# Cross-attention start-up reordered: weight splits, first two batches' projections, PSUM slots, a clock-warming job and the sync engine's load order

A Trainium2 kernel in raw Bass, reviewed for correctness before it was run.

## The reference

~~~python
import numpy as np
import jax
import jax.numpy as jnp
def _softmax(x, axis=-1):
    return jax.nn.softmax(x, axis=axis)
def _gelu(x):
    return jax.nn.gelu(x, approximate=True)
def _silu(x):
    return jax.nn.silu(x)
def _sigmoid(x):
    return jax.nn.sigmoid(x)
def _layernorm(x, axis=-1, eps=1e-05):
    m = jnp.mean(x, axis=axis, keepdims=True)
    v = jnp.var(x, axis=axis, keepdims=True)
    return (x - m) / jnp.sqrt(v + eps)
def _scatter_add(tgt, idx, src, axis=0):
    return tgt.at[idx].add(src)
def _segment_sum(src, seg, n):
    return jax.ops.segment_sum(src, seg, n)
kernel_name = 'mk_xattn_ffn_d1_seqx_r4_f78b94'
def setup_inputs(seed: int=0):
    np.random.seed(seed)
    _w = jnp.asarray
    def _rec_inputs():
        import jax
        import jax.numpy as jnp
        _rk = jax.random.key(seed)
        x = 7.22e-05 + 1 * jax.random.normal(jax.random.fold_in(_rk, 1), (4, 512, 256), jnp.float32)
        _lenS = 512 - jax.random.randint(jax.random.fold_in(_rk, 7), (4,), 0, max(1, 512 // 4) + 1, jnp.int32)
        _lenS2 = 1024 - jax.random.randint(jax.random.fold_in(_rk, 8), (4,), 0, max(1, 1024 // 4) + 1, jnp.int32)
        _ctx_1024P = jax.random.normal(jax.random.fold_in(_rk, 11), (4, 16, 256), jnp.float32)
        _ctx_1024c = jax.random.dirichlet(jax.random.fold_in(_rk, 511), 0.3 * jnp.ones((16,), jnp.float32), (4, 1024))
        _ctx_1024t = jnp.einsum('bsk,bkd->bsd', _ctx_1024c, _ctx_1024P)
        _ctx_1024t = _ctx_1024t * jax.lax.rsqrt(jnp.mean(jnp.square(_ctx_1024t)) + 1e-12) * 0.953939
        ctx_1024 = 4.13588e-05 + 0.999923 * (_ctx_1024t + 0.3 * jax.random.normal(jax.random.fold_in(_rk, 611), (4, 1024, 256), jnp.float32))
        _validS = jnp.arange(512)[None, :] < _lenS[:, None]
        _validS2 = jnp.arange(1024)[None, :] < _lenS2[:, None]
        _causal = jnp.tril(jnp.ones((512, 512), dtype=bool))
        mask_BxS2_ik0 = jnp.where(jnp.broadcast_to(_validS2[:, :], (4, 1024)), 0, 1).astype(jnp.int32)
        return (x, ctx_1024, mask_BxS2_ik0)
    x, ctx_1024, mask_BxS2_ik0 = _rec_inputs()
    def _L0_xattn_setup():
        import jax, jax.numpy as jnp
        import numpy as np
        B, S, D, H = (4, 512, 256, 16)
        DK = D // H
        def _rope(x):
            s, d = (x.shape[-2], x.shape[-1])
            inv_freq = 1.0 / 10000.0 ** (jnp.arange(0, d, 2, dtype=jnp.float32) / d)
            angles = jnp.arange(s, dtype=jnp.float32)[:, None] * inv_freq[None, :]
            ang = jnp.repeat(angles, 2, axis=-1)
            cos, sin = (jnp.cos(ang), jnp.sin(ang))
            xp = x.reshape(*x.shape[:-1], d // 2, 2)
            rot = jnp.stack((-xp[..., 1], xp[..., 0]), axis=-1).reshape(x.shape)
            return x * cos + rot * sin
        key = jax.random.key(seed)
        ks = jax.random.split(key, 8)
        scale = 1.0 / np.sqrt(D)
        return {'q': jax.random.normal(ks[0], (B, S, D), dtype=jnp.float32), 'k': jax.random.normal(ks[1], (B, S, D), dtype=jnp.float32), 'v': jax.random.normal(ks[2], (B, S, D), dtype=jnp.float32), 'mask': jax.random.randint(ks[3], (B, S), 0, 2, dtype=jnp.int32), 'w_q': jax.random.normal(ks[4], (D, D), dtype=jnp.float32) * scale, 'w_k': jax.random.normal(ks[5], (D, D), dtype=jnp.float32) * scale, 'w_v': jax.random.normal(ks[6], (D, D), dtype=jnp.float32) * scale, 'w_o': jax.random.normal(ks[7], (D, D), dtype=jnp.float32) * scale}
    _L0_xattn_all = _L0_xattn_setup()
    _L0_xattn_in = {k: v for k, v in _L0_xattn_all.items() if k in ('w_q', 'w_k', 'w_v', 'w_o')}
    del _L0_xattn_all
    def _L0_ffn_setup():
        import jax, jax.numpy as jnp
        import numpy as np
        EPS = 1e-05
        NUM_HEADS = 16
        NUM_KV_HEADS = 4
        NUM_EXPERTS = 8
        TOP_K = 2
        def _layernorm(x, w, b):
            mu = jnp.mean(x, axis=-1, keepdims=True)
            var = jnp.mean((x - mu) ** 2, axis=-1, keepdims=True)
            return (x - mu) * jax.lax.rsqrt(var + EPS) * w + b
        key = jax.random.key(seed)
        ks = jax.random.split(key, 8)
        S, B, H = (256, 4, 256)
        F = 512
        hd = H // NUM_HEADS
        qkv_out = (NUM_HEADS + 2 * NUM_KV_HEADS) * hd
        w_scale = 0.02
        return {'hidden_states': jax.random.normal(ks[0], (S, B, H), jnp.float32), 'ln1_weight': jnp.ones((H,), jnp.float32), 'ln1_bias': jnp.zeros((H,), jnp.float32), 'ln2_weight': jnp.ones((H,), jnp.float32), 'ln2_bias': jnp.zeros((H,), jnp.float32), 'qkv_weight': jax.random.normal(ks[1], (qkv_out, H), jnp.float32) * w_scale, 'proj_weight': jax.random.normal(ks[2], (H, H), jnp.float32) * w_scale, 'router_weight': jax.random.normal(ks[3], (NUM_EXPERTS, H), jnp.float32) * w_scale, 'moe_w1': jax.random.normal(ks[4], (NUM_EXPERTS, H, F), jnp.float32) * w_scale, 'moe_w2': jax.random.normal(ks[5], (NUM_EXPERTS, F, H), jnp.float32) * w_scale}
    _L0_ffn_all = _L0_ffn_setup()
    _L0_ffn_in = {k: v for k, v in _L0_ffn_all.items() if k in ('ln1_weight', 'ln1_bias', 'ln2_weight', 'ln2_bias', 'qkv_weight', 'proj_weight', 'router_weight', 'moe_w1', 'moe_w2')}
    del _L0_ffn_all
    return {'x': x, 'ctx_1024': ctx_1024, 'mask_BxS2_ik0': mask_BxS2_ik0, 'L0_xattn_w_q': _L0_xattn_in['w_q'], 'L0_xattn_w_k': _L0_xattn_in['w_k'], 'L0_xattn_w_v': _L0_xattn_in['w_v'], 'L0_xattn_w_o': _L0_xattn_in['w_o'], 'L0_ffn_ln1_weight': _L0_ffn_in['ln1_weight'], 'L0_ffn_ln1_bias': _L0_ffn_in['ln1_bias'], 'L0_ffn_ln2_weight': _L0_ffn_in['ln2_weight'], 'L0_ffn_ln2_bias': _L0_ffn_in['ln2_bias'], 'L0_ffn_qkv_weight': _L0_ffn_in['qkv_weight'], 'L0_ffn_proj_weight': _L0_ffn_in['proj_weight'], 'L0_ffn_router_weight': _L0_ffn_in['router_weight'], 'L0_ffn_moe_w1': _L0_ffn_in['moe_w1'], 'L0_ffn_moe_w2': _L0_ffn_in['moe_w2']}
def reference(x, ctx_1024, mask_BxS2_ik0, L0_xattn_w_q, L0_xattn_w_k, L0_xattn_w_v, L0_xattn_w_o, L0_ffn_ln1_weight, L0_ffn_ln1_bias, L0_ffn_ln2_weight, L0_ffn_ln2_bias, L0_ffn_qkv_weight, L0_ffn_proj_weight, L0_ffn_router_weight, L0_ffn_moe_w1, L0_ffn_moe_w2):
    import jax
    import jax.numpy as jnp
    def _L0_xattn_ref(q, k, v, mask, w_q, w_k, w_v, w_o):
        import jax, jax.numpy as jnp
        import numpy as np
        B, S, D, H = (4, 512, 256, 16)
        DK = D // H
        def _rope(x):
            s, d = (x.shape[-2], x.shape[-1])
            inv_freq = 1.0 / 10000.0 ** (jnp.arange(0, d, 2, dtype=jnp.float32) / d)
            angles = jnp.arange(s, dtype=jnp.float32)[:, None] * inv_freq[None, :]
            ang = jnp.repeat(angles, 2, axis=-1)
            cos, sin = (jnp.cos(ang), jnp.sin(ang))
            xp = x.reshape(*x.shape[:-1], d // 2, 2)
            rot = jnp.stack((-xp[..., 1], xp[..., 0]), axis=-1).reshape(x.shape)
            return x * cos + rot * sin
        def split_heads(x):
            b, s, _ = x.shape
            return x.reshape(b, s, H, DK).transpose(0, 2, 1, 3)
        query = split_heads(q @ w_q.T)
        key_ = split_heads(k @ w_k.T)
        value = split_heads(v @ w_v.T)
        query = _rope(query)
        key_ = _rope(key_)
        scores = jnp.einsum('bhqd,bhkd->bhqk', query, key_) / np.sqrt(DK)
        scores = jnp.where(mask[:, None, None, :] == 0, -10000.0, scores)
        attn = jax.nn.softmax(scores, axis=-1)
        x = jnp.einsum('bhqk,bhkd->bhqd', attn, value)
        x = x.transpose(0, 2, 1, 3).reshape(q.shape[0], -1, H * DK)
        return x @ w_o.T
    def _L0_ffn_ref(hidden_states, ln1_weight, ln1_bias, ln2_weight, ln2_bias, qkv_weight, proj_weight, router_weight, moe_w1, moe_w2):
        import jax, jax.numpy as jnp
        import numpy as np
        EPS = 1e-05
        NUM_HEADS = 16
        NUM_KV_HEADS = 4
        NUM_EXPERTS = 8
        TOP_K = 2
        def _layernorm(x, w, b):
            mu = jnp.mean(x, axis=-1, keepdims=True)
            var = jnp.mean((x - mu) ** 2, axis=-1, keepdims=True)
            return (x - mu) * jax.lax.rsqrt(var + EPS) * w + b
        S, B, H = hidden_states.shape
        hd = H // NUM_HEADS
        rep = NUM_HEADS // NUM_KV_HEADS
        scale = 1.0 / hd ** 0.5
        ln1_out = _layernorm(hidden_states, ln1_weight, ln1_bias)
        qkv = jnp.einsum('sbh,oh->sbo', ln1_out, qkv_weight)
        q = qkv[..., :NUM_HEADS * hd].reshape(S, B, NUM_HEADS, hd)
        k = qkv[..., NUM_HEADS * hd:(NUM_HEADS + NUM_KV_HEADS) * hd].reshape(S, B, NUM_KV_HEADS, hd)
        v = qkv[..., (NUM_HEADS + NUM_KV_HEADS) * hd:].reshape(S, B, NUM_KV_HEADS, hd)
        k = jnp.repeat(k, rep, axis=2)
        v = jnp.repeat(v, rep, axis=2)
        scores = jnp.einsum('sbhd,tbhd->bhst', q, k) * scale
        causal = jnp.tril(jnp.ones((S, S), bool))
        scores = jnp.where(causal, scores, jnp.finfo(scores.dtype).min)
        probs = jax.nn.softmax(scores, axis=-1)
        attn = jnp.einsum('bhst,tbhd->sbhd', probs, v).reshape(S, B, H)
        proj_out = jnp.einsum('sbh,oh->sbo', attn, proj_weight)
        hidden_after_attn = hidden_states + proj_out
        ln2_out = _layernorm(hidden_after_attn, ln2_weight, ln2_bias)
        x = ln2_out.reshape(-1, H)
        logits = jnp.einsum('th,eh->te', x, router_weight)
        gate = jax.nn.softmax(logits, axis=-1)
        top_probs, top_idx = jax.lax.top_k(gate, TOP_K)
        h_mid = jax.nn.gelu(jnp.einsum('th,ehf->etf', x, moe_w1))
        expert_out = jnp.einsum('etf,efh->eth', h_mid, moe_w2)
        e_ids = jnp.arange(NUM_EXPERTS)[:, None, None]
        weights = jnp.sum(jnp.where(top_idx[None] == e_ids, top_probs[None], 0.0), axis=-1)
        moe_out = jnp.einsum('eth,et->th', expert_out, weights).reshape(S, B, H)
        return hidden_after_attn + moe_out
    x = x + _L0_xattn_ref(_layernorm(x, axis=-1), ctx_1024, ctx_1024, mask_BxS2_ik0, L0_xattn_w_q, L0_xattn_w_k, L0_xattn_w_v, L0_xattn_w_o)
    x = x + _L0_ffn_ref(_layernorm(x, axis=-1), L0_ffn_ln1_weight, L0_ffn_ln1_bias, L0_ffn_ln2_weight, L0_ffn_ln2_bias, L0_ffn_qkv_weight, L0_ffn_proj_weight, L0_ffn_router_weight, L0_ffn_moe_w1, L0_ffn_moe_w2)
    return x
_drawn_inputs = setup_inputs
def setup_inputs(seed=0):
    import zlib
    import numpy as np
    out = dict(_drawn_inputs(seed))
    spreads = {'L0_ffn_ln1_weight': (1.0, 0.6),
     'L0_ffn_ln1_bias': (0.0, 0.8),
     'L0_ffn_ln2_weight': (1.0, 0.6),
     'L0_ffn_ln2_bias': (0.0, 0.8)}
    factors = {'L0_ffn_router_weight': 6.762, 'L0_ffn_moe_w1': 6.035, 'L0_ffn_moe_w2': 5.846}
    for name, (base, spread) in spreads.items():
        noise = np.random.default_rng([zlib.crc32(name.encode()), seed]).standard_normal(out[name].shape)
        drawn = base * np.exp(spread * noise) if base else spread * noise
        out[name] = jnp.asarray(drawn.astype(out[name].dtype))
    for name, factor in factors.items():
        out[name] = (out[name] * factor).astype(out[name].dtype)
    return out
~~~

## The kernel before

This version passed the check below.

Parts that the change does not touch are left out, as marked.

~~~python
import numpy as np
import collections
import concourse.bass as bass
from concourse import mybir
from contextlib import ExitStack
F32 = mybir.dt.float32
F32R = mybir.dt.float32r
BF16 = mybir.dt.bfloat16
I32 = mybir.dt.int32
U32 = mybir.dt.uint32
ALU = mybir.AluOpType
ACT = mybir.ActivationFunctionType
AX = mybir.AxisListType
P = 128
B, SQ, SK, D = 4, 512, 1024, 256
H, DK = 16, 16
KC = D // P
QT, KT = SQ // P, SK // P
NT = B * QT
EPS = 1e-5
MASKED = -10000.0
PAIRS = 4
UNITS = 2 * B
QUADS = 2 * UNITS
GROUPS = QUADS * KT
R_MASK = 3 * DK
R_MAX = R_MASK + 1
R_ALL = R_MAX + 2
HALF = 64
AHEAD = 4
LEAD = 3
PLAN = [(18, (26, 27, 28, 30), (), (3, 12), (9, 10, 11, 14, 16, 17, 18, 19), ()),
        (None, (), (4, 5, 6, 7, 9, 10, 11, 12), (7, 16), (18, 19, 20, 22, 23, 24, 25, 27), (13, 14, 15, 16)),
        (-6, (3, 4, 6, 7), (13, 14, 15, 16, 17, 18, 19, 20), (), (), (8, 10, 11, 12)),
        (None, (), (), (), (), (8, 10, 11, 12))]
def final(order, *begin):
    return next(j for j in reversed(order) if j[:len(begin)] == begin)
def attention_order():
    def maxes(quad):
        return [("max", quad, hp, qt, kh) for hp in range(2) for qt in range(QT) for kh in range(2)] + [("nm", quad), ("mxt", quad)]
    before = [("rate", 0), ("xn", 0), ("w", "q"), ("c", 0, 1), ("w", "k"), ("mask", 0), ("xT", 0), ("k", 0, 1, 0), ("k", 0, 1, 1), ("rope", 0, 1), ("c", 0, 0),
              ("q", 0, 0), ("q", 0, 1), ("rope", 0, 2), ("k", 0, 0, 0), ("k", 0, 0, 1), ("rope", 0, 0), ("w", "v"), ("w", "o")]
    before += [("v", 0, g, n) for g in range(2) for n in range(2)]
    before += [("rate", 1), ("c", 1, 0), ("c", 1, 1)] + [("xn", 1, n) for n in range(QT)]
    keys, vals = [[(kind, 1, n // 4, n // 2 % 2, n % 2) for n in range(8)] for kind in "kv"]
    first = [("max", 0, hp, qt, kh) for kh in (1, 0) for hp in range(2) for qt in range(QT)]
    for n, j in enumerate(first):
        before += [j] + (keys + vals)[n:n + 1] * (n < 12) + [("rope", 1, 0)] * (n == 3) + [("rope", 1, 1)] * (n == 7) + [("xT", 1)] * (n == 7)
    before += [("nm", 0), vals[4], vals[5], ("mxt", 0)] + maxes(1)[:2] + vals[6:] + maxes(1)[2:AHEAD]
    timed = []
    for b in range(B):
        g, t = 32 * b, b + 1
        x, q, v, c, k, o = PLAN[b]
        if b == 0:
            timed += [(n + 2.2, ("q", 1, n // 2, n % 2)) for n in range(4)] + [(5.5, ("rope", 1, 2))]
        if x is not None:
            r = 2 if b == 0 else t
            timed += [(g + x + n, ("xn", r, n)) for n in range(QT)] + [(g + x + 6.2, ("xT", r))]
            timed += [(g + at + 0.2, ("q", r, n // 2, n % 2)) for n, at in enumerate(q)] + [(g + q[-1] + 0.5, ("rope", r, 2))]
        timed += [(g + at + 0.2, ("v", t, n // 4, n // 2 % 2, n % 2)) for n, at in enumerate(v)]
        if k:
            timed += [(g + at + 0.5, ("c", t + 1, n)) for n, at in enumerate(c)]
            timed += [(g + at + 0.2, ("k", t + 1, n // 4, n // 2 % 2, n % 2)) for n, at in enumerate(k)] + [(g + k[4 * n + 3] + 0.5, ("rope", t + 1, n)) for n in range(2)]
        if b > 0:
            timed += [(g + 2.2, ("oT", b - 1))] + [(g + at + 0.2, ("oP", b - 1, n // 2, n % 2)) for n, at in enumerate(o)]
    for quad in range(QUADS - 1):
        timed.append((8 * quad + 9.1, ("out", quad)))
    timed += [(GROUPS - 12.8, ("oT0", B - 1)), (GROUPS - 9.5, ("oP0", B - 1))]
    for quad in range(1, QUADS):
        first, last = max(8 * (quad - 1) - LEAD, 0), 8 * quad - LEAD
        todo = maxes(quad)[AHEAD if quad == 1 else 0:]
# ... lines 72 to 74 left out
    def steps_of(g):
# ... lines 76 to 79 left out
        steps = [("score", 4 * g)] + [("job", j) for j in tops[:1]] + [("score", 4 * g + 1)] + [("weigh", g - 1)] * (g > 0)
        steps += [("score", 4 * g + 2)] + [("job", j) for j in tops[1:2]] + [("score", 4 * g + 3)]
        return steps + [("job", j) for j in tops[2:] + rest]
    steps = [steps_of(g) for g in range(GROUPS)]
    after = [("moments", 0), ("warm", GROUPS), ("out", QUADS - 1), ("warm", GROUPS + 1), ("oT1", B - 1), ("warm", GROUPS + 2), ("oP1", B - 1, 0), ("tile0", 0), ("oP1", B - 1, 1), ("warm", GROUPS + 3)]
    after += [("root0", 0), ("again0", 0), ("root0", 1), ("rates0", 0)]
    order = before + [j for now in steps for what, j in now if what == "job"] + after
    index = {j: n for n, j in enumerate(order)}
    assert len(index) == len(order)
    for b in range(1, B):
        assert index[("xT", b - 1)] < index[("xn", b, 0)] and index[final(order, "q", b - 1)] < index[("xT", b)]
        assert all(index[final(order, "v", b - 1, g)] < index[("c", b, g)] for g in range(2))
        assert b < 2 or index[final(order, "oP", b - 2)] < index.get(("oT", b - 1), index.get(("oT0", b - 1)))
    return order, index, before, steps, after
SEAM = {GROUPS: 4, GROUPS + 1: 7, GROUPS + 2: 4, GROUPS + 3: 8}
FILL = 684
FILL_AT = range(5, 62)
def cross_attention(nc, ctx, io, xt, wide, narrow, values, ident, mv1, rates, split_dram, list_dram):
    order, index, before, group_steps, after = attention_order()
    def sb(name, shape, dt=F32):
        return ctx.enter_context(nc.sbuf_tensor(name, shape, dt))
    def sem(name):
        return ctx.enter_context(nc.semaphore(name))
    rate1, rate2, shift1, shift2 = rates
    w_hi = {w: sb(f"w{w}_hi", [P, KC, D], F32R) for w in "qkvo"}
    w_lo = {w: sb(f"w{w}_lo", [P, KC, D], F32R) for w in "qkvo"}
    tab = sb("tab", [P, 2, 2, 512])
    keep = [sb(f"keep{i}", [P, 512]) for i in range(2)]
    stats = sb("stats", [P, NT, 6])
    mv = sb("mv", [P, NT, 2])
# ... lines 110 to 127 left out
    NP = 8
# ... lines 129 to 140 left out
    q_dram = nc.dram_tensor("q_pieces", [B, 3, 2, P, SQ], F32, kind="Internal").ap()
    k_dram = nc.dram_tensor("k_pieces", [B, R_MAX, H, SK], F32, kind="Internal").ap()
# ... lines 143 to 151 left out
    split_in, split_out = [[sem(f"split_{n}{i}") for i in range(3)] for n in ("in", "out")]
    maxrow_in = [sem(f"maxrow_in{i}") for i in range(2)]
    turned_out = [sem(f"turned_out{i}") for i in range(3)]
    values_prepared, filled = sem("values_prepared"), sem("filled")
    var_set, std_set, shift_set = sem("var_set"), sem("std_set"), sem("shift_set")
    dve_step, pool_step = sem("dve_step"), sem("pool_step")
    pe_done, dve_done, act_done, pool_done = sem("pe_done"), sem("dve_done"), sem("act_done"), sem("pool_done")
    score_ready, exp_done, pv_done, outT_set = sem("score_ready"), sem("exp_done"), sem("pv_done"), sem("outT_set")
    BY_DVE = {("rope", 0, 2), ("rope", 0, 0)}
    def turned_by_dve(j):
        return ("rope", j[1], 2 if j[0] == "q" else j[2]) in BY_DVE
    def on_pe(j):
        return j[0] in ("xT", "q", "k", "v", "max", "mxt", "out", "oT", "oT0", "oT1", "oP", "oP0", "oP1", "warm")
    def on_act(j):
        return j[0] in ("w", "xT", "v", "mxt", "oT", "oT0", "oT1", "root0") or j[0] == "xn" and j[1] > 0 or (j[0] in ("q", "k") and not turned_by_dve(j))
    def lo_by_pool(j):
        return j[0] == "c" and j[1] > 0 or j in (("w", "v"), ("w", "o"))
    def on_dve(j):
        return j[0] in ("xT", "max", "nm", "out", "oT", "oT0", "oT1", "oP", "oP1", "moments", "tile0", "again0", "rates0") or j in (("xn", 0),) or j in (("c", 0, 0), ("c", 0, 1)) or j in BY_DVE or (j[0] in ("q", "k") and turned_by_dve(j)) or (j[0] == "w" and not lo_by_pool(j))
    def on_pool(j):
        return lo_by_pool(j) or (j[0] == "rope" and j not in BY_DVE)
    def counted(mine):
        n, out = 0, {}
        for j in order:
            if mine(j):
                n += 1
                out[j] = n
        return out
    pe_no, act_no, dve_no, pool_no = counted(on_pe), counted(on_act), counted(on_dve), counted(on_pool)
    def in_ring(j):
        return j[0] in ("q", "k", "v", "mxt", "score", "oP") or j[0] == "out" and j[1] < QUADS - 1
    def emptied_by_act(j):
        return j[0] in ("v", "mxt") or j[0] in ("q", "k") and not turned_by_dve(j)
    ring = [j for j in before if in_ring(j)]
    for now in group_steps:
        ring += [("score", j) if what == "score" else j for what, j in now if what == "score" or what == "job" and in_ring(j)]
    ring_no = {j: n for n, j in enumerate(ring)}
    wide_slot, wide_before, held = {}, {}, None
    for j in order:
        if j[0] == "pair" or on_pe(j) and not in_ring(j) and j[0] != "warm":
            if j[0] == "oP1":
                wide_slot[j], wide_before[j] = held, None
                continue
            n = len(wide_slot) % 2 if held is None else 1 - held
            wide_slot[j] = n
            wide_before[j] = next((i for i in reversed(list(wide_slot)[:-1]) if wide_slot[i] == n), None)
            if j[0] == "oP0":
                held = n
    def by_pe(j):
        return pe_done, pe_no[j]
    def by_act(j):
        return act_done, act_no[j]
    def by_dve(j):
        return dve_done, dve_no[j]
    def by_pool(j):
        return pool_done, pool_no[j]
    def by_splitter(j):
        return by_pool(j) if lo_by_pool(j) else by_dve(j)
    def by_turner(j):
        return by_dve(j) if j in BY_DVE else by_pool(j)
    def last_of(*begin):
        return final(order, *begin)
    def pieces_of(j):
# ... lines 215 to 236 left out
    in_sets = [j for j in blocks if j != ("rope", 0, 2)]
    def set_of(b, part):
        return 2 if (b, part) == (0, 2) else in_sets.index(("rope", b, part)) % 2
    def sets_stored(j):
# ... lines 241 to 251 left out
    def _(sp):
        def load_x(b):
            sp.dma_start(xt[:, QT * b:QT * b + QT, :],
                         io["x"][SQ * b:SQ * b + SQ, :].rearrange("(t p) d -> p t d", p=P)).then_inc(x_in[b], 16)
        def load_context(b, g):
            n = c_blocks.index((b, g))
            if n > 0:
                sp.wait_ge(*by_splitter(("c", *c_blocks[n - 1])))
            sp.dma_start(craw[:, :, :], io["ctxT"][:, SK * b + 512 * g:SK * b + 512 * g + 512].rearrange("(k p) t -> p k t", p=P)).then_inc(c_in, 16)
        def load_keep(b, g):
            n = k_blocks.index(("rope", b, g))
            if n >= 2:
                sp.wait_ge(*by_turner(k_blocks[n - 2]))
            sp.dma_start(keep[n % 2][:, :].bitcast(I32), io["mask"].rearrange("(b k) p -> b (k p)", b=B)[b:b + 1, 512 * g:512 * g + 512].to_broadcast([P, 512])).then_inc(keep_in[n % 2], 16)
        def store_turned(b, part):
            sp.wait_ge(*by_turner(("rope", b, part)))
            i = set_of(b, part)
            for n, src in enumerate((turn_a, turn_a, turn_b) if part == 2 else (turn_a, turn_b, turn_a)):
# ... lines 270 to 274 left out
        def stored(b, part):
            sp.wait_ge(*sets_stored(("rope", b, part)))
        def landed(u, heads, parts=(0, 1)):
            if u == 0 and heads.start == 0:
                return half_in if parts == (0,) else quad_in
            return stack_in[u % 3]
        def freed(u):
            if u >= 3:
                sp.wait_ge(score_ready, 64 * (u - 2))
        def load_queries(u, heads=slice(0, PAIRS)):
            b, c = divmod(u, 2)
            freed(u)
            stored(b, 2)
            q = q_dram[b].rearrange("a e (d c i h) t -> c i (a e d) h t", c=2, i=2, h=PAIRS)[c]
            for i in range(2):
                sp.dma_start(qst[u % 3][HALF * i:HALF * i + R_MASK, heads, :].bitcast(F32), q[i][:, heads, :]).then_inc(landed(u, heads), 16)
        def load_keys(u, heads=slice(0, PAIRS), parts=(0, 1)):
            b, c = divmod(u, 2)
            freed(u)
# ... lines 294 to 301 left out
        def load_table(half):
            sp.dma_start(tab[:, half, :, :], io["tab"][:, half]).then_inc(tab_in[half], 16)
        def load_max_rows(quad):
            u, h = quad // 2, 2 * (quad % 2)
            sp.wait_ge(*by_act(("mxt", quad)))
            for i in range(2):
                r = HALF * i
# ... lines 309 to 314 left out
        load_keep(0, 1)
        sp.dma_start(mask_i, io["mask"]).then_inc(mask_in, 16)
        load_table(1)
        load_keep(0, 0)
# ... lines 319 to 321 left out
        for b in range(B):
            sp.dma_start(k_dram[b, R_MASK].rearrange("h (k p) -> k h p", p=P),
                         mask_s[KT * b:KT * b + KT, :].unsqueeze(1).to_broadcast([KT, H, P])).then_inc(shut_out[b], 16)
        sp.wait_ge(*by_pe(("xT", 0)))
        sp.dma_start(next_raw, io["ctxT"][:, SK + 512:2 * SK].rearrange("(k p) t -> p k t", p=P)).then_inc(next_in, 16)
        sp.wait_ge(ones_in, 12 * 16)
        load_context(1, 0)
        store_turned(0, 2)
        store_turned(0, 1)
        load_keep(1, 0)
        load_queries(0, slice(0, 2))
        load_keys(0, slice(0, 2), (1,))
        store_turned(0, 0)
        load_keys(0, slice(0, 2), (0,))
        load_queries(0, slice(2, PAIRS))
        load_keys(0, slice(2, PAIRS))
        load_queries(1)
        load_keys(1)
        load_keep(1, 1)
        load_max_rows(0)
        store_turned(1, 0)
        store_turned(1, 1)
        for b in range(B):
            t = b + 1
            if t + 1 < B:
                load_keep(t + 1, 0)
                load_keep(t + 1, 1)
                load_context(t + 1, 0)
            load_max_rows(4 * b + 1)
            if t < B:
                load_keys(2 * t)
                store_turned(t, 2)
            if t + 1 < B:
                load_context(t + 1, 1)
            load_max_rows(4 * b + 2)
            if t < B:
                load_queries(2 * t)
            load_max_rows(4 * b + 3)
            if t + 1 < B:
                store_turned(t + 1, 0)
            if t < B:
                load_queries(2 * t + 1)
                load_keys(2 * t + 1)
                load_max_rows(4 * b + 4)
            if t + 1 < B:
                store_turned(t + 1, 1)
    def turn(engine, step, settle, b, part):
        i = set_of(b, part)
        a, z = turn_a[i], turn_b[i]
        taken = ("rope", b, part) in BY_DVE
        cos, sin = (tab[:, part % 2, n, :].unsqueeze(1).to_broadcast([P, 2, 512]) for n in range(2))
        if part < 2 and not taken:
            n = k_blocks.index(("rope", b, part))
            step(engine.tensor_scalar(keep[n % 2][:, :], keep[n % 2][:, :].bitcast(I32), 0.0, 0.0, ALU.is_equal, ALU.is_equal))
            settle()
            step(engine.tensor_tensor(a[:, :, :], a[:, :, :], keep[n % 2][:, :].unsqueeze(1).to_broadcast([P, 2, 512]), ALU.mult))
            settle()
        if part < 2 or not taken:
            step(engine.tensor_tensor(z[:, :, :], a[:, :, :], cos, ALU.mult))
            settle()
# ... lines 382 to 392 left out
    def _(pool):
# ... lines 394 to 409 left out
        for j in order:
            if not on_pool(j):
                continue
            if j[0] == "c":
# ... lines 414 to 418 left out
                raw = next_raw if (b, g) == (1, 1) else craw[:, :, :]
                pool.wait_ge(*by_pe(last_of("v", b - 1, g)))
                step(nc.gpsimd.tensor_copy(c_hi[g][:, :, :], raw))
                settle()
# ... lines 423 to 426 left out
            else:
                b, part = j[1:]
                pool.wait_ge(*by_act(last_of("q", b) if part == 2 else last_of("k", b, part)))
                pool.wait_ge(tab_in[part % 2], 16)
                if part < 2:
                    pool.wait_ge(*kept(j))
                turn(nc.gpsimd, step, settle, b, part).then_inc(pool_done, 1)
        for i in range(2):
            pool.wait_ge(*sets_stored([j for j in in_sets if set_of(*j[1:]) == i][-1]))
        pieces = []
        for e in range(E_):
# ... lines 438 to 462 left out
    def _(act):
# ... lines 464 to 466 left out
        load_weight("k")
        act.dma_start(ident[:, :], io["ident"]).then_inc(ident_in, 16)
        for w in "vo":
            load_weight(w)
# ... lines 471 to 474 left out
        def job(j):
# ... lines 476 to 490 left out
            if kind == "xn":
                b, t = j[1:]
                if t == 0:
                    act.wait_ge(*by_pe(("xT", b - 1)))
                    if b == 1:
                        act.wait_ge(*by_pool(("c", 1, 1)))
                    act.wait_ge(shift_set, 1)
                n = QT * b + t
                nc.scalar.activation(xn[:, t, :], xt[:, n, :], ACT.Identity, scale=rstd[:, n:n + 1], bias=shift[:, n:n + 1]).then_inc(act_done, 1)
                return
            act.wait_ge(*by_pe(j))
# ... lines 502 to 533 left out
        def exponential_of_pair(g):
            n = 4 * g
            act.wait_ge(score_ready, n + 2)
            act.wait_ge(pv_done, (n + 1 - NP) // 4 + 1)
            nc.scalar.activation(probs[:, n % NP:n % NP + 2, :], wide[wide_slot["pair", g]][:, :, :], ACT.Exp, scale=DK ** -0.5).then_inc(exp_done, 2)
        def take_out(quad):
            act.wait_ge(pv_done, 8 * (quad + 1))
# ... lines 541 to 547 left out
        act.wait_ge(ones_in, 12 * 16)
        act.wait_ge(*sets_stored(("rope", 0, 2)))
        for w in ("v", "o"):
            act.wait_ge(*by_pool(("w", w)))
        for g, now in enumerate(group_steps):
            if g in FILL_AT:
# ... lines 554 to 569 left out
    def _(dve):
# ... lines 571 to 596 left out
        for j in order:
# ... lines 598 to 612 left out
            elif kind == "moments":
                dve.wait_ge(*by_dve(last_of("oP", B - 2)))
                tiles = [(t, b) for b in range(B - 1) for t in range(QT)]
                for t, b in tiles:
# ... lines 617 to 633 left out
            elif kind in ("xT", "oT", "oT0", "oT1"):
                dve.wait_ge(*by_act(j))
                hi, lo = pieces_of(j)
                last = nc.vector.tensor_tensor(lo[:, turned(j), :], slot[:, turned(j), :], hi[:, turned(j), :].bitcast(F32), ALU.subtract)
            elif kind == "rope":
                b, part = j[1:]
                dve.wait_ge(*by_dve(last_of("q", b) if part == 2 else last_of("k", b, part)))
                dve.wait_ge(tab_in[part % 2], 16)
                last = turn(nc.vector, step, settle, b, part)
            elif kind == "k":
                b, g, eo = j[1:]
                dve.wait_ge(*kept(("rope", b, g)))
                if eo == 0:
                    n_keep = k_blocks.index(("rope", b, g)) % 2
                    step(nc.vector.tensor_scalar(keep[n_keep][:, :], keep[n_keep][:, :].bitcast(I32), 0.0, None, ALU.not_equal))
                    settle()
                last = nc.vector.tensor_tensor(turn_a[set_of(b, g)][:, eo, :], slot, keep[n_keep][:, :], ALU.mult)
            elif kind == "q":
                b, eo = j[1:]
                n = set_of(b, 2)
                dve.wait_ge(tab_in[0], 16)
                step(nc.vector.tensor_tensor(turn_b[n][:, eo, :], slot, tab[:, 0, 0, :], ALU.mult))
                last = nc.vector.tensor_tensor(turn_a[n][:, eo, :], slot, tab[:, 0, 1, :], ALU.mult)
            elif kind == "max":
                quad, hp, qt, kh = j[1:]
                last = nc.vector.tensor_reduce(mx[quad % 2][:, qt, :, hp, kh], slot[:, :, :], axis=AX.X, op=ALU.max)
            elif kind == "nm":
                quad = j[1]
                dve.wait_ge(*by_dve(last_of("max", quad)))
                step(nc.vector.tensor_reduce(nm[:, :, :, :], mx[quad % 2][:, :, :, :, :], axis=AX.X, op=ALU.max, negate=True))
                settle()
                if quad >= 2:
                    dve.wait_ge(*by_pe(("mxt", quad - 2)))
                step(nc.vector.tensor_copy(mh[quad % 2][:, :, :, 0, :], nm[:, :, :, :]))
                settle()
                last = nc.vector.tensor_tensor(mh[quad % 2][:, :, :, 1, :], nm[:, :, :, :], mh[quad % 2][:, :, :, 0, :].bitcast(F32), ALU.subtract)
            elif kind == "out":
                b, first = j[1] // 4, 64 * (j[1] % 4)
                if b > 0 and first == 0:
                    dve.wait_ge(*by_pe(("oT", b - 1)))
                if j[1] > 0:
                    dve.wait_ge(*by_dve(("out", j[1] - 1)))
# ... lines 676 to 689 left out
            elif kind == "tile0":
                dve.wait_ge(*by_dve(("oP1", B - 1, 0)))
                step(nc.vector.bn_stats(stats[:, QT * (B - 1), :], xt[:, QT * (B - 1), :]))
                settle()
# ... lines 694 to 716 left out
    def _(pe):
        pe.wait_ge(ident_in, 16)
        def product(out, left, right):
            passes = [(a, c, k) for a, c in ((0, 0), (0, 1), (1, 0)) for k in range(KC)]
            for n, (a, c, k) in enumerate(passes):
                last = nc.tensor.matmul(out, left(a, k), right(c, k), start=n == 0, stop=n == len(passes) - 1)
            return last
        def weight(w, cols=slice(0, D)):
            return lambda a, k: (w_hi, w_lo)[a][w][:, k, cols]
        def transposed(kind, cols):
            return lambda a, k: pieces_of((kind,))[a][:, k, cols]
        def context(g, cols):
            return lambda a, k: (c_hi, c_lo)[a][g][:, k, cols]
        def project_inputs(j):
            kind = j[0]
            if kind == "q" and j[2] == 0:
                pe.wait_ge(*by_dve(("xT", j[1])))
                pe.wait_ge(*by_splitter(("w", "q")))
            elif kind == "k" and j[3] == 0:
                pe.wait_ge(*by_splitter(("c", j[1], j[2])))
                pe.wait_ge(*by_splitter(("w", "k")))
            elif kind == "v" and j[1:] == (0, 0, 0):
                pe.wait_ge(*by_splitter(("w", "v")))
            elif kind == "oP":
                pe.wait_ge(*by_dve(("oT", j[1])))
                pe.wait_ge(*by_splitter(("w", "o")))
        def project(j):
            kind, slot = j[0], slot_of(j)
            if kind == "q":
                cols = columns(j[3:])
                return product(slot[:, cols], weight("q", slice(P * j[2], P * j[2] + P)), transposed("xT", cols))
            if kind == "k":
                g, eo, cols = j[2], j[3], columns(j[4:])
                return product(slot[:, cols], weight("k", slice(P * eo, P * eo + P)), context(g, cols))
            if kind == "v":
                b, g, n = j[1:4]
                for i in j[4:] or range(2):
                    last = product(slot[:, columns((i,))], context(g, slice(P * (2 * n + i), P * (2 * n + i) + P)), weight("v"))
                return last
            b, n, i = j[1:]
            t = 2 * n + i
            return product(slot[:, columns((i,))], transposed("oT", slice(P * t, P * t + P)), weight("o"))
        def part(slot, k, t, a, c):
            return nc.tensor.matmul(slot[:, t // 2, D * (t % 2):D * (t % 2) + D], (aT_hi, aT_lo)[a][:, k, P * t:P * t + P], (w_hi, w_lo)[c]["o"][:, k, :],
                                    start=(k, t % 2, a, c) == (0, 0, 0, 0), stop=(k, t % 2, a) == (1, 1, 1))
        def pair(g):
            if slot_emptied(("pair", g)):
                pe.wait_ge(*slot_emptied(("pair", g)))
            score(4 * g)
            score(4 * g + 1)
        def job(j):
            if j[0] == "pair":
                pair(j[1])
            if not on_pe(j):
                return
            kind = j[0]
            if kind == "warm":
                pe.wait_ge(exp_done, 4 * GROUPS)
                for i in range(SEAM[j[1]]):
                    last = nc.tensor.matmul(narrow[0][:, 0:P], ident[:, :], ident[:, :], start=True, stop=True)
                last.then_inc(pe_done, 1)
                return
            slot = slot_of(j)
            if slot_emptied(j):
                pe.wait_ge(*slot_emptied(j))
            if kind == "xT":
                pe.wait_ge(*(by_act(("xn", j[1], QT - 1)) if j[1] > 0 else by_dve(("xn", 0))))
                for k in range(KC):
                    for t in range(QT):
                        last = nc.tensor.transpose(slot[:, k, P * t:P * t + P], xn[:, t, P * k:P * k + P], ident[:, :])
            elif kind in ("q", "k", "v", "oP"):
                project_inputs(j)
                last = project(j)
            elif kind == "max":
                quad, hp, qt, kh = j[1:]
                u, h = quad // 2, 2 * (quad % 2) + hp
                if (quad, hp, qt) == (0, 0, 0):
                    pe.wait_ge(*((quad_in, 64) if kh == 1 else (half_in, 32)))
                if (hp, qt, kh) == (0, 0, 0) and (quad % 2 == 0 and quad > 0 or quad == 1):
                    pe.wait_ge(stack_in[u % 3], 64 * (u // 3 + 1))
# ... lines 797 to 800 left out
            elif kind == "mxt":
                pe.wait_ge(*by_dve(("nm", j[1])))
                for qt in range(QT):
                    last = nc.tensor.transpose(slot[0:8, P * qt:P * qt + P],
# ... lines 805 to 821 left out
            elif kind in ("oT", "oT0", "oT1"):
                pe.wait_ge(*by_dve(("out", 4 * j[1] + (1 if kind == "oT0" else 3))))
                for k in range(KC)[turned(j)]:
                    for t in range(QT):
                        last = nc.tensor.transpose(slot[:, k, P * t:P * t + P], attn[:, t, P * k:P * k + P], ident[:, :])
            last.then_inc(pe_done, 1)
        def score(n):
            g, hq = divmod(n, 4)
            u, quad, kt = g // 16, g // 8, g % 8
# ... lines 831 to 833 left out
            if ("score", n) in ring_no and slot_emptied(("score", n)):
                pe.wait_ge(*slot_emptied(("score", n)))
            nc.tensor.matmul(score_bank(n), kst[u % 3][r:r + R_ALL, h, P * kt:P * kt + P],
                             qst[u % 3][r:r + R_ALL, h, :], start=True, stop=True).then_inc(score_ready, 1)
        def weigh(g):
            b, kt = g // 32, g % 8
# ... lines 840 to 842 left out
            if g % 32 == 0:
                pe.wait_ge(*by_act(last_of("v", b, 1)))
            if kt == 0 and g > 0:
                pe.wait_ge(outT_set, g // 8)
# ... lines 847 to 864 left out
E_, F, EH = 8, 512, 4
FC = F // P
REP = H // EH
QKV = D + 2 * EH * DK
LEAST = -3.4028234663852886e38
TOKENS = B * SQ
TILES = 2 * TOKENS // P + E_ - 1
ROWS = (E_ - 1) * TOKENS + TILES * P
WIDE = D + 2
FAR = 1 << 24
# ... lines 875 to 953 left out
def second_block(nc, ctx, io, xt, wide, narrow, values, w1, w2, split_dram, ident, lncol, mv1, rates, list_dram, out, table, keep, far, y_first, y_in):
# ... lines 955 to 957 left out
    def sb(name, shape, dt=F32):
        return ctx.enter_context(nc.sbuf_tensor(name, shape, dt))
    def sem(name):
        return ctx.enter_context(nc.semaphore(name))
# ... lines 962 to 979 left out
    SLOT = (0, 1, 3, 6)
# ... lines 981 to 1012 left out
    LOAD_BEHIND = [("n2", j) for j in range(QT)] + [("twin", j) for j in range(QT)] + [("full2", j, 0) for j in range(QT)]
    ON_PE = ("T", "qkv", "ao", "proj", "T2", "router", "rank")
    ON_ACT = ("root", "first", "yout", "qkvout", "exps", "v0", "aout", "keep", "n2", "twin", "full2", "rexp")
    ON_DVE = ("moments", "again", "rates", "score", "top", "shares", "mix", "hadd", "stats", "rn", "gates", "place", "ids", "firstd", "n2d")
# ... lines 1017 to 1030 left out
    def group_rows(j, tokens, a):
        return qkvs[j % 2][:, tokens, a:a + EH * DK].unsqueeze(2)
    def keys(j, s):
        return group_rows(j, slice(0, s + 1), D).to_broadcast([P, s + 1, REP, EH * DK])
    def values_of(j, tokens):
# ... lines 1036 to 1094 left out
    def _(act):
# ... lines 1096 to 1108 left out
        for item in order:
# ... lines 1110 to 1142 left out
            elif kind == "v0":
                j = item[1]
                act.wait_ge(*by_act("qkvout", j, 0))
                if j > 0:
                    act.wait_ge(*by_pe("ao", j - 1, 0))
                nc.scalar.activation(by_turn(prod[:, 0:1, :]), values_of(j, slice(0, 1)).to_broadcast([P, 1, REP, EH * DK]), ACT.Copy).then_inc(act_done, 1)
            elif kind == "aout":
                j, c = item[1:]
# ... lines 1151 to 1185 left out
    def _(dve):
# ... lines 1187 to 1201 left out
        for item in order:
# ... lines 1203 to 1262 left out
            elif kind == "hadd":
                j, i = item[1:]
                dve.wait_ge(*by_pe("proj", j, 2 * i + 1))
                dve.wait_ge(*by_act("keep", j))
                half = hs[j][:, 2 * i:2 * i + 2, :]
                last = nc.vector.tensor_tensor(half, proj_bank[:, :].rearrange("p (s d) -> p s d", s=2), half, ALU.add)
# ... lines 1269 to 1380 left out
    def _(pe):
        def product(dst, rows, cols, w):
            for k in range(KC):
                last = nc.tensor.matmul(dst, rows[:, k, cols], w[:, k, :], start=k == 0, stop=k == KC - 1)
# ... lines 1385 to 1390 left out
        for item in order:
# ... lines 1392 to 1395 left out
            if kind in ("T", "T2"):
# ... lines 1397 to 1407 left out
                keep_clock(bank, WARM.get(item, 0))
                pe.wait_ge(*by_act("first" if kind == "T" else "n2", j))
                if kind == "T" and j == 0:
                    pe.wait_ge(*by_dve("firstd", 0))
# ... lines 1412 to 1450 left out
            else:
# ... lines 1452 to 1457 left out
                for s in range(B):
                    last = nc.tensor.matmul(total_bank, ones, both[:, s, :], start=s == 0, stop=s == B - 1)
            last.then_inc(pe_done, 1)
        pe.wait_ge(*by_dve("place", QT - 1))
        keep_clock(T_bank, WARM_END)
        pe.wait_ge(scattered[QT - 1], 16 * 8)
        keep_clock(T_bank, WARM_LANDED)
EARLY = 2
WARM_END, WARM_LANDED, WARM_FIRST = 45, 12, 8
WARM = {("T2", 3, 0): 22, ("router", 3): 3, ("T", 0, 0): 4, ("qkv", 0, 0): 6, ("qkv", 1, 0): 8}
SLOTS = 8
LANES = 4
PIECES = 6
def experts_block(nc, ctx, wide, narrow, values, w1, w2, ident, lncol, list_dram, out, table, keep, far, y_first, y_in):
    (w1_hi, w1_lo), (w2_hi, w2_lo) = w1, w2
    def sb(name, shape, dt=F32):
        return ctx.enter_context(nc.sbuf_tensor(name, shape, dt))
    def sem(name):
        return ctx.enter_context(nc.semaphore(name))
# ... lines 1477 to 1550 left out
    def _(dve):
        def mask(n):
            dve.wait_ge(y_in[n % SLOTS], 16 * (n // SLOTS + 1))
            nc.vector.tensor_tensor(rows(n).bitcast(I32), rows(n).bitcast(I32), keep[:, n:n + 1].to_broadcast([P, WIDE]), ALU.bitwise_and).then_inc(kept, 1)
            dve.wait_ge(kept, n + 1)
            nc.vector.tensor_tensor(token[:, n:n + 1], rows(n)[:, D:D + 1].bitcast(U32), far[:, n:n + 1], ALU.bitwise_or).then_inc(token_set, 1)
# ... lines 1557 to 1635 left out
def tables():
# ... lines 1637 to 1645 left out
    return {"tab": np.ascontiguousarray(turn), "ident": np.eye(P, dtype=np.float32), "iota": np.tile(experts, (P, 1)),
            "region": np.tile(TOKENS * experts, (P, 1)), "below": np.where(rows[:, None] < rows[None, :], one, np.uint16(0)),
            "every": np.full((P, P), one), "tokid": np.ascontiguousarray(tokid), "steps39": np.tile(np.arange(TILES, dtype=np.float32), (P, 1)), "lane": rows[:, None], "turns": np.tile(16.0 * ((np.arange(TILES, dtype=np.float32) - 1) // LANES), (P, 1)).astype(np.float32),
            "upto": np.tile((experts[None, :, None] >= experts[None, None, :]).astype(np.float32), (P, 1, 1))}
def program(nc, io, out):
    with ExitStack() as ctx:
        xt = ctx.enter_context(nc.sbuf_tensor("xt", [P, NT, D], F32))
        wide = [ctx.enter_context(nc.psum_tensor(f"wide{i}", [P, 2, 512], F32)) for i in range(2)]
        narrow = [ctx.enter_context(nc.psum_tensor(f"narrow{i}", [P, 512], F32)) for i in range(3)]
        values = ctx.enter_context(nc.psum_tensor("values", [P, 512], F32))
        ident = ctx.enter_context(nc.sbuf_tensor("ident", [P, P], F32))
        mv1 = ctx.enter_context(nc.sbuf_tensor("mv1", [P, QT, B, 2], F32))
        rates = [ctx.enter_context(nc.sbuf_tensor(n, [P, QT, B], F32)) for n in ("rate1", "rate2", "shift1", "shift2")]
        split_dram = {}
        for n in ("w1", "w2"):
            split_dram[n] = [[nc.dram_tensor(f"{n}_{half}{e}", [P, KC * F], F32, kind="Internal").ap() for half in ("hi", "lo")] for e in range(E_)]
        list_dram = nc.dram_tensor("list_rows", [ROWS, WIDE], U32, kind="Internal").ap()
        with ExitStack() as part:
            cross_attention(nc, part, io, xt, wide, narrow, values, ident, mv1, rates, split_dram, list_dram)
        w1 = [ctx.enter_context(nc.sbuf_tensor(f"w1_{n}", [P, E_, KC, F], F32R)) for n in ("hi", "lo")]
        w2 = [ctx.enter_context(nc.sbuf_tensor(f"w2_{n}", [P, E_, FC, D], F32R)) for n in ("hi", "lo")]
        table = ctx.enter_context(nc.sbuf_tensor("table", [1, 3, TILES], I32))
        keep = ctx.enter_context(nc.sbuf_tensor("keep", [P, TILES], I32))
        far = ctx.enter_context(nc.sbuf_tensor("far", [P, TILES], U32))
        y_first = ctx.enter_context(nc.sbuf_tensor("y_first", [P, EARLY, WIDE], F32))
        y_in = [ctx.enter_context(nc.semaphore(f"y_in{i}")) for i in range(SLOTS)]
        lncol = ctx.enter_context(nc.sbuf_tensor("lncol", [P, 4, KC], F32))
# ... lines 1673 to 1676 left out
def kernel(**inputs):
# ... lines 1678 to 1680 left out
    T = np.ascontiguousarray
# ... lines 1682 to 1697 left out
    io = {n: nc.dram_tensor("in_" + n, v.shape, mybir.dt.from_np(v.dtype), kind="ExternalInput").ap() for n, v in arrays.items()}
    out = nc.dram_tensor("out", (B * SQ, D), F32, kind="ExternalOutput").ap()
# ... lines 1700 to 1703 left out
~~~

## The change

The change shortens the lead-in to the attention groups. It splits `w_v` earlier and `w_o` later, and moves batch 0's second key block from the narrow PSUM ring to the wide slots. It runs batch 1's first key block and all its values before the first maxima, behind a run of dummy matmuls that keeps the PE clock up. Batch 1's normalisation and transpose move into the first groups, its queries move two groups later, and the sync queue issues the first max rows and context loads earlier to match.

~~~diff
--- before.py
+++ after.py
@@ -37,23 +37,22 @@
     return next(j for j in reversed(order) if j[:len(begin)] == begin)
 def attention_order():
     def maxes(quad):
         return [("max", quad, hp, qt, kh) for hp in range(2) for qt in range(QT) for kh in range(2)] + [("nm", quad), ("mxt", quad)]
-    before = [("rate", 0), ("xn", 0), ("w", "q"), ("c", 0, 1), ("w", "k"), ("mask", 0), ("xT", 0), ("k", 0, 1, 0), ("k", 0, 1, 1), ("rope", 0, 1), ("c", 0, 0),
-              ("q", 0, 0), ("q", 0, 1), ("rope", 0, 2), ("k", 0, 0, 0), ("k", 0, 0, 1), ("rope", 0, 0), ("w", "v"), ("w", "o")]
+    before = [("rate", 0), ("xn", 0), ("w", "q"), ("c", 0, 1), ("w", "k"), ("mask", 0), ("xT", 0), ("k", 0, 1, 0), ("w", "v"), ("k", 0, 1, 1), ("rope", 0, 1), ("c", 0, 0),
+              ("q", 0, 0), ("q", 0, 1), ("rope", 0, 2), ("k", 0, 0, 0), ("k", 0, 0, 1), ("rope", 0, 0)]
     before += [("v", 0, g, n) for g in range(2) for n in range(2)]
-    before += [("rate", 1), ("c", 1, 0), ("c", 1, 1)] + [("xn", 1, n) for n in range(QT)]
-    keys, vals = [[(kind, 1, n // 4, n // 2 % 2, n % 2) for n in range(8)] for kind in "kv"]
-    first = [("max", 0, hp, qt, kh) for kh in (1, 0) for hp in range(2) for qt in range(QT)]
-    for n, j in enumerate(first):
-        before += [j] + (keys + vals)[n:n + 1] * (n < 12) + [("rope", 1, 0)] * (n == 3) + [("rope", 1, 1)] * (n == 7) + [("xT", 1)] * (n == 7)
-    before += [("nm", 0), vals[4], vals[5], ("mxt", 0)] + maxes(1)[:2] + vals[6:] + maxes(1)[2:AHEAD]
+    before += [("rate", 1), ("c", 1, 0), ("c", 1, 1), ("w", "o"), ("heat", 0), ("k", 1, 0, 0), ("k", 1, 0, 1), ("rope", 1, 0)] + [("v", 1, g, n) for g in range(2) for n in range(2)]
+    before += [("max", 0, hp, qt, kh) for kh in (1, 0) for hp in range(2) for qt in range(QT)] + [("nm", 0)]
+    last = [("k", 1, 1, n // 2, n % 2) for n in range(4)]
+    before += last[:2] + [("mxt", 0)] + maxes(1)[:2] + last[2:] + maxes(1)[2:AHEAD] + [("rope", 1, 1)]
     timed = []
     for b in range(B):
         g, t = 32 * b, b + 1
         x, q, v, c, k, o = PLAN[b]
         if b == 0:
-            timed += [(n + 2.2, ("q", 1, n // 2, n % 2)) for n in range(4)] + [(5.5, ("rope", 1, 2))]
+            timed += [(0.3 * n, ("xn", 1, n)) for n in range(QT)] + [(2.5, ("xT", 1))]
+            timed += [(n + 4.2, ("q", 1, n // 2, n % 2)) for n in range(4)] + [(7.5, ("rope", 1, 2))]
         if x is not None:
             r = 2 if b == 0 else t
             timed += [(g + x + n, ("xn", r, n)) for n in range(QT)] + [(g + x + 6.2, ("xT", r))]
             timed += [(g + at + 0.2, ("q", r, n // 2, n % 2)) for n, at in enumerate(q)] + [(g + q[-1] + 0.5, ("rope", r, 2))]
@@ -91,8 +90,9 @@
         assert all(index[final(order, "v", b - 1, g)] < index[("c", b, g)] for g in range(2))
         assert b < 2 or index[final(order, "oP", b - 2)] < index.get(("oT", b - 1), index.get(("oT0", b - 1)))
     return order, index, before, steps, after
 SEAM = {GROUPS: 4, GROUPS + 1: 7, GROUPS + 2: 4, GROUPS + 3: 8}
+HEAT = 18
 FILL = 684
 FILL_AT = range(5, 62)
 def cross_attention(nc, ctx, io, xt, wide, narrow, values, ident, mv1, rates, split_dram, list_dram):
     order, index, before, group_steps, after = attention_order()
@@ -160,9 +160,9 @@
     BY_DVE = {("rope", 0, 2), ("rope", 0, 0)}
     def turned_by_dve(j):
         return ("rope", j[1], 2 if j[0] == "q" else j[2]) in BY_DVE
     def on_pe(j):
-        return j[0] in ("xT", "q", "k", "v", "max", "mxt", "out", "oT", "oT0", "oT1", "oP", "oP0", "oP1", "warm")
+        return j[0] in ("xT", "q", "k", "v", "max", "mxt", "out", "oT", "oT0", "oT1", "oP", "oP0", "oP1", "warm", "heat")
     def on_act(j):
         return j[0] in ("w", "xT", "v", "mxt", "oT", "oT0", "oT1", "root0") or j[0] == "xn" and j[1] > 0 or (j[0] in ("q", "k") and not turned_by_dve(j))
     def lo_by_pool(j):
         return j[0] == "c" and j[1] > 0 or j in (("w", "v"), ("w", "o"))
@@ -178,18 +178,18 @@
                 out[j] = n
         return out
     pe_no, act_no, dve_no, pool_no = counted(on_pe), counted(on_act), counted(on_dve), counted(on_pool)
     def in_ring(j):
-        return j[0] in ("q", "k", "v", "mxt", "score", "oP") or j[0] == "out" and j[1] < QUADS - 1
+        return j[0] in ("q", "k", "v", "mxt", "score", "oP") and j[:3] != ("k", 0, 0) or j[0] == "out" and j[1] < QUADS - 1
     def emptied_by_act(j):
         return j[0] in ("v", "mxt") or j[0] in ("q", "k") and not turned_by_dve(j)
     ring = [j for j in before if in_ring(j)]
     for now in group_steps:
         ring += [("score", j) if what == "score" else j for what, j in now if what == "score" or what == "job" and in_ring(j)]
     ring_no = {j: n for n, j in enumerate(ring)}
     wide_slot, wide_before, held = {}, {}, None
     for j in order:
-        if j[0] == "pair" or on_pe(j) and not in_ring(j) and j[0] != "warm":
+        if j[0] == "pair" or on_pe(j) and not in_ring(j) and j[0] not in ("warm", "heat"):
             if j[0] == "oP1":
                 wide_slot[j], wide_before[j] = held, None
                 continue
             n = len(wide_slot) % 2 if held is None else 1 - held
@@ -334,20 +334,22 @@
         store_turned(0, 0)
         load_keys(0, slice(0, 2), (0,))
         load_queries(0, slice(2, PAIRS))
         load_keys(0, slice(2, PAIRS))
+        load_keep(1, 1)
+        load_max_rows(0)
         load_queries(1)
         load_keys(1)
-        load_keep(1, 1)
-        load_max_rows(0)
         store_turned(1, 0)
+        load_context(2, 0)
         store_turned(1, 1)
         for b in range(B):
             t = b + 1
             if t + 1 < B:
                 load_keep(t + 1, 0)
                 load_keep(t + 1, 1)
-                load_context(t + 1, 0)
+                if b > 0:
+                    load_context(t + 1, 0)
             load_max_rows(4 * b + 1)
             if t < B:
                 load_keys(2 * t)
                 store_turned(t, 2)
@@ -356,14 +358,16 @@
             load_max_rows(4 * b + 2)
             if t < B:
                 load_queries(2 * t)
             load_max_rows(4 * b + 3)
-            if t + 1 < B:
+            if b == 0:
                 store_turned(t + 1, 0)
             if t < B:
                 load_queries(2 * t + 1)
                 load_keys(2 * t + 1)
                 load_max_rows(4 * b + 4)
+            if 0 < b and t + 1 < B:
+                store_turned(t + 1, 0)
             if t + 1 < B:
                 store_turned(t + 1, 1)
     def turn(engine, step, settle, b, part):
         i = set_of(b, part)
@@ -646,9 +650,9 @@
                 if eo == 0:
                     n_keep = k_blocks.index(("rope", b, g)) % 2
                     step(nc.vector.tensor_scalar(keep[n_keep][:, :], keep[n_keep][:, :].bitcast(I32), 0.0, None, ALU.not_equal))
                     settle()
-                last = nc.vector.tensor_tensor(turn_a[set_of(b, g)][:, eo, :], slot, keep[n_keep][:, :], ALU.mult)
+                last = nc.vector.tensor_tensor(turn_a[set_of(b, g)][:, eo, :], slot[:, 0, :], keep[n_keep][:, :], ALU.mult)
             elif kind == "q":
                 b, eo = j[1:]
                 n = set_of(b, 2)
                 dve.wait_ge(tab_in[0], 16)
@@ -746,9 +750,9 @@
                 cols = columns(j[3:])
                 return product(slot[:, cols], weight("q", slice(P * j[2], P * j[2] + P)), transposed("xT", cols))
             if kind == "k":
                 g, eo, cols = j[2], j[3], columns(j[4:])
-                return product(slot[:, cols], weight("k", slice(P * eo, P * eo + P)), context(g, cols))
+                return product((slot if in_ring(j) else slot[:, 0, :])[:, cols], weight("k", slice(P * eo, P * eo + P)), context(g, cols))
             if kind == "v":
                 b, g, n = j[1:4]
                 for i in j[4:] or range(2):
                     last = product(slot[:, columns((i,))], context(g, slice(P * (2 * n + i), P * (2 * n + i) + P)), weight("v"))
@@ -772,8 +776,15 @@
             kind = j[0]
             if kind == "warm":
                 pe.wait_ge(exp_done, 4 * GROUPS)
                 for i in range(SEAM[j[1]]):
+                    last = nc.tensor.matmul(narrow[0][:, 0:P], ident[:, :], ident[:, :], start=True, stop=True)
+                last.then_inc(pe_done, 1)
+                return
+            if kind == "heat":
+                pe.wait_ge(*by_pool(("rope", 0, 1)))
+                pe.wait_ge(*by_act(last_of("v", 0)))
+                for i in range(HEAT):
                     last = nc.tensor.matmul(narrow[0][:, 0:P], ident[:, :], ident[:, :], start=True, stop=True)
                 last.then_inc(pe_done, 1)
                 return
             slot = slot_of(j)
~~~

## The check

The check is the build for the chip, then a run in the instruction-level simulator with its race detector on. The run must end, and the outputs must be finite and agree with the reference within bounds. The ways it can end:

A. it passes
B. a data race: two accesses to the same memory (SBUF, PSUM or DRAM) that nothing orders, a PSUM bank conflict among them
C. a semaphore race: a wait that different increments can meet, or an increment or clear that is not ordered with a wait and can change what the wait sees
D. deadlock or hang: instructions wait on each other for ever, whether the build finds the cycle, the simulator stops, or the run times out
E. NaN or inf turns up in an output or on the way
F. wrong values: finite, but they differ from the reference by more than the check allows
G. a read of memory that was never written or still holds another tile's data, or an access out of bounds
H. the build refuses the kernel: no space, an operand or instruction that the hardware rules do not allow, or a check of the builder such as low-precision accumulation
I. the chip stops the program with an error

## The review, before the run

**PSUM, narrow ring.** With `("k", 0, 0, *)` taken out, the ring starts k010, k011, q00, q01, v000, v001, v010, v011, then k100 (8), k101 (9), v100 (10), v101 (11), v110 (12). The heat job writes `narrow[0]` outside the ring. The last user of that bank is v010 (number 6), emptied by ACT. Heat waits `by_act(last_of("v", 0))`, which is v011 and so later on ACT. The next user, k101, is on PE itself. Safe.

**PSUM, wide slots.** xT0 takes slot 0, k000 slot 1, k001 slot 0, and the first max slot 1. `turned_by_dve` holds for both key jobs, so DVE empties them. Writer and reader both use `slot[:, 0, :]`. The helpers `slot_of` and `slot_emptied` are not shown. They should follow `in_ring` and `wide_before`. Plausibly safe.

**Counts.** `heat` is in `on_pe` and increments `pe_done` once. It is excluded from `wide_slot` and returns before `slot_of`. Safe.

**Turn sets.** The rope order is still 01, 02, 00, 10, 11, 12, 20, 21, so the sets and `k_blocks` parities keep their values.

**Sync queue.** `load_max_rows(0)` waits for mxt 0, which needs k110 out of ACT. That needs set 1 stored by `store_turned(0, 0)`, earlier in the queue. `store_turned(1, 0)` comes before q1 needs set 0. `load_context(2, 0)` needs only batch 1's split. For b = 1, `store_turned(3, 0)` now follows `load_max_rows(8)`. Maxima 8 use unit 4, and set 0 is next wanted by q3 near group 67. No cycle found.

**xn and `next_raw`.** xn 1 still waits `by_pool(("c", 1, 1))`, now inside the groups.

**Context pieces, overwritten.** k(1,1) now follows v(1,1), but c(2,1) waits only for `last_of("v", 1, 1)`. Pool runs rope(1,1) first. That waits for ACT's k(1,1), which waits for PE. Ordered.

**Context pieces, first read: least trust.** Pool writes `c_hi[1]` and `c_lo[1]` in job c(1,1), and PE reads them through `context(g, cols)`. The only PE wait on a context split is in `project_inputs`: `elif kind == "k" and j[3] == 0: pe.wait_ge(*by_splitter(("c", j[1], j[2])))`. A `v` job waits only when `j[1:] == (0, 0, 0)`, and then only for `w_v`.

The old order put all eight batch 1 key jobs before any value job, so k(1,1,0,0) covered v(1,1). The new order is k100, k101, v100, v101, v110, v111, then the maxima, and only then k(1,1,0,0).

Pool counts are w_v 1, rope01 2, c10 3, c11 4, w_o 5. Before v110, PE has waited for Pool count 2 (heat) and 3 (k100). Count 4 is never required.

Indirect paths do not supply it:
- v110's slot wait is on ACT's k101.
- The k10 evacuations should need only their PE jobs and set 0's store of rope(0,1).
- ACT's wait for c(1,1) sits in xn 1, which has moved after this point.
- DVE's maxima come later.

The Trainium skill's "Trainium Architecture — The Big Picture" says engines run in parallel and synchronise only through semaphores.

By time it may look harmless. Two key and two value jobs occupy PE for about 5 µs if each is six 512-column passes at the warm bf16 rate. Pool's copy and subtract of 1024 elements take roughly 3 µs. That is luck of timing, not order, and a race detector should report Pool's writes of `c_hi[1]`/`c_lo[1]` against v110's reads. If Pool were late, v110 would read batch 0's context, giving finite wrong values.

**Numerics and shapes.** The four-part `k` and `v` tuples were already used for batch 0. No arithmetic changes.

A 6%, B 86%, C 1%, D 3%, E 0%, F 2%, G 1%, H 1%, I 0%

Forecast: B

## The result

The version failed with a data race.

~~~text
RaceCondition: Single-core race (core 0)
READ(c_hi1) without proper synchronization with prior op WRITE(c_hi1) which is Pool instruction #32, but this READ is only synchronized with Pool instructions through #31.
Prior Instruction I-314 :  PL TensorCopy wait:S[pe_done]>=11 out=[dt.float32r@c_hi1_set:[[1024, 128], [1, 1024]]] in=[dt.float32@xn_set:[[1024, 128], [1, 1024]]]  update:S[pool_step]++1
Current Instruction I-3611 :  PE Matmult wait:S[act_done]>=13 out=[dt.float32@narrow0_set:[[512, 128], [1, 256]]] in=[dt.float32r@wv_hi_set:[[512, 128], [1, 256]], dt.float32r@c_hi1_set:[[1024, 128], [1, 128]]] start_tensor_calc=True stop_tensor_calc=False tile_size=(128, 128) tile_position=(0, 0) 
~~~

## The repair

A later version passed the same check. Against the failing version:

~~~diff
--- before.py
+++ after.py
@@ -735,18 +735,20 @@
             kind = j[0]
             if kind == "q" and j[2] == 0:
                 pe.wait_ge(*by_dve(("xT", j[1])))
                 pe.wait_ge(*by_splitter(("w", "q")))
             elif kind == "k" and j[3] == 0:
                 pe.wait_ge(*by_splitter(("c", j[1], j[2])))
                 pe.wait_ge(*by_splitter(("w", "k")))
             elif kind == "v" and j[1:] == (0, 0, 0):
                 pe.wait_ge(*by_splitter(("w", "v")))
+            elif kind == "v" and j[1] == 1 and j[3] == 0:
+                pe.wait_ge(*by_splitter(("c", 1, j[2])))
             elif kind == "oP":
                 pe.wait_ge(*by_dve(("oT", j[1])))
                 pe.wait_ge(*by_splitter(("w", "o")))
         def project(j):
             kind, slot = j[0], slot_of(j)
             if kind == "q":
                 cols = columns(j[3:])
                 return product(slot[:, cols], weight("q", slice(P * j[2], P * j[2] + P)), transposed("xT", cols))
             if kind == "k":
~~~

## Why

**The fault.** The value projection of batch 1's second context half reads the split context with no wait for the Pool job that splits it.

The reader is `product(slot[:, columns((i,))], context(g, ...), weight("v"))` in `project`, for `("v", 1, 1, 0)`. The writer is Pool in job `("c", 1, 1)`: `step(nc.gpsimd.tensor_copy(c_hi[g][:, :, :], raw))`.

In the printed code PE waits for a context split in only one place, the key branch: `elif kind == "k" and j[3] == 0:` with `pe.wait_ge(*by_splitter(("c", j[1], j[2])))`. In `project_inputs` a value job waits only when `j[1:] == (0, 0, 0)`, and then only for `w_v`. Values therefore relied on a key job of the same context half coming earlier on PE.

The old order kept that promise. It emitted `(keys + vals)[n:n + 1]`, all eight batch 1 key jobs before any value job. The new order runs k(1,0,0), k(1,0,1), the four batch 1 value jobs and the maxima of quad 0. Only then does it reach k(1,1,0,0), which carries the wait for `("c", 1, 1)`.

**Matching the message.**
- PE jobs in order are xT0 1, k010 2, k011 3, q00 4, q01 5, k000 6, k001 7, v000 8, v001 9, v010 10, v011 11. The copy's `pe_done>=11` is `by_pe(last_of("v", 0, 1))`, so Pool instruction #32 is the copy of `("c", 1, 1)`. Its source `xn_set` fits `next_raw`, which in the printed code is the source of that job alone.
- ACT jobs are w_q 1, w_k 2, xT0 3, k010 4, w_v 5, k011 6, four batch 0 values 7 to 10, w_o 11, k100 12, k101 13. In the ring k101 is number 9 and v110 is number 12, both on `narrow[0]`. The matmul's `act_done>=13` with output `narrow0` is therefore v110 waiting for k101's slot to be emptied.
- Pool jobs are w_v 1, rope(0,1) 2, c(1,0) 3, c(1,1) 4. Before v110, PE has waited for count 2 in `heat` and count 3 in k100. This fits "only synchronized with Pool instructions through #31", with #31 the last instruction of c(1,0).

The slot wait gives no hidden help, because ACT's wait for `by_pool(("c", 1, 1))` is in `xn` of batch 1. That job moved to the timed jobs of the attention groups, after this point.

**The repair.** The two added lines make a batch 1 value job with `j[3] == 0` wait for `by_splitter(("c", 1, j[2]))`. For `g = 1` this is `pool_done >= 4`, placed on PE before the first matmul of v110. v111 follows in PE's own order and inherits it. For `g = 0` the wait repeats what k100 already required.

The wait needs no later PE job. Its Pool job needs `pe_done` 11, and v011 precedes v110.

This is a cure, since PE now cannot read until the split's completion has been counted. The `c_lo[1]` reads should be covered as well, because the awaited job includes that piece. The line that attaches its increment is left out.

The heat job, the move of k(0,0) to wide slots, the weight order and the sync queue's order are unchanged by the repair, and the repaired version passes with them.

**Not settled.** The run stopped at the first race. Whether PE really got ahead of Pool, and what values would have come out, was not shown.

## On a chip

The fault is real on a chip: Pool and PE run in parallel and meet only through semaphores (the Trainium skill, "Trainium Architecture — The Big Picture"), and the code had no wait that put this read after this write. If Pool were late, v110 would read batch 0's context or a mix of both batches and give finite wrong values for batch 1. How often that would happen rests on timing that no run measured.

## The review in hindsight

The forecast was right, and it named the pair that the tool reported. The deciding step was asking which wait in `project_inputs` a value job passes through: "The only PE wait on a context split is in `project_inputs`". The review then compared the old and new job order to see that k(1,1,0,0) no longer precedes v(1,1).

Counting Pool jobs closed the argument: "Count 4 is never required." The message says the same in Pool instructions, through #31 but not #32. The review also looked for indirect order through the slot wait on ACT's k101, which is the `act_done>=13` in the message, and found that it did not reach c(1,1).

It did not let its own estimate, in which Pool finishes before PE arrives, count as order. That estimate assumed the bf16 matmul rate for float32r operands. Nothing shown supports the rate, but the forecast did not depend on it.

## What to carry to other kernels

When jobs are reordered in a hand-synchronised kernel, list for every operand of each moved job the wait that covers its first read, and see whether that wait belongs to the job itself or to an earlier neighbour on the same engine. A wait inherited from a neighbour is lost as soon as the neighbour moves behind. Count the producer's semaphore value that the reader has really required, including through slot waits on third engines, and do not accept an estimate that the producer finishes first.
